# A change to a kernel

A Trainium2 kernel in raw Bass. Each change is traced through the code before it is run; then its result is given, and at the end why.

## The inputs

The reference program's inputs, by name, type and shape:

~~~text
L0_attn_x: float32 [8, 512, 128]
L0_attn_Wq: float32 [128, 128]
L0_attn_bq: float32 [128]
L0_attn_Wk: float32 [128, 128]
L0_attn_bk: float32 [128]
L0_attn_Wv: float32 [128, 128]
L0_attn_bv: float32 [128]
L0_attn_Wp: float32 [128, 128]
L0_attn_bp: float32 [128]
L0_attn_lambda_q1: float32 [8, 1, 8]
L0_attn_lambda_k1: float32 [8, 1, 8]
L0_attn_lambda_q2: float32 [8, 1, 8]
L0_attn_lambda_k2: float32 [8, 1, 8]
L0_ffn_router_weight: float32 [8, 128]
L0_ffn_ff_pre_act_weight: float32 [8, 512, 128]
L0_ffn_gate_weight: float32 [8, 512, 128]
L0_ffn_ff_post_act_weight: float32 [8, 128, 512]
L1_attn_W_K: float32 [16, 64, 128]
L1_attn_W_Q: float32 [16, 64, 128]
L1_attn_W_V: float32 [16, 64, 128]
L1_attn_W_O: float32 [128, 1024]
L1_ffn_router_w: float32 [128, 8]
L1_ffn_router_bias: float32 []
L1_ffn_gate_w: float32 [8, 128, 64]
L1_ffn_up_w: float32 [8, 128, 64]
L1_ffn_down_w: float32 [8, 64, 128]
L1_ffn_s_gate_w: float32 [128, 256]
L1_ffn_s_up_w: float32 [128, 256]
L1_ffn_s_down_w: float32 [256, 128]
~~~

## The kernel

This version passes the check below. Parts that the changes do not touch are left out, as marked.

~~~python
from collections import Counter
import numpy as np
import concourse.bass as bass
from concourse import mybir
from concourse.alu_op_type import AluOpType as ALU
F32 = mybir.dt.float32
F32R = mybir.dt.float32r
BF16 = mybir.dt.bfloat16
I32 = mybir.dt.int32
U32 = mybir.dt.uint32
ACT = mybir.ActivationFunctionType
AX = mybir.AxisListType
NB = 8
NT = 32
E = 8
# ... lines 16 to 40 left out
    def wait_ge(self, sem, value):
        if value > self.seen.get(sem.name, 0):
            self.e.wait_ge(sem, value)
            self.seen[sem.name] = value
class Signal:
    def __init__(self, nc, name, marks, step=1):
        self.sem = nc.alloc_semaphore(name)
        self.marks = list(marks)
        self.value = {m: step * (i + 1) for i, m in enumerate(self.marks)}
        self.no = {m: i for i, m in enumerate(self.marks)}
        self.step = step
        self.n = 0
    def inc(self, *mark):
        assert self.marks[self.n] == mark, (self.sem.name, self.marks[self.n], mark)
        self.n += 1
        return self.sem, self.step
    def at(self, *mark):
        return self.sem, self.value[mark]
# ... lines 59 to 62 left out
    def inc(self):
        self.n += 1
        return self.sem, 1
# ... lines 66 to 71 left out
    def inc(self):
        self.n += 1
        return self.sem, 16
    def at(self, n):
        return self.sem, 16 * n
def schedule():
    units = []
    def add(kind, *key):
        units.append((kind, key))
    def prep(b):
        add("ln", "p", b)
        yield
        add("apply", "p", b)
        yield
        add("turn", b)
# ... lines 87 to 92 left out
        add("q_stack", b)
        yield
        add("k_stack", b)
# ... lines 96 to 99 left out
        add("diff", b)
        yield
        add("at", b)
        yield
        add("op", b)
        yield
    def route(b):
        add("ln", "r", b)
        yield
        add("apply", "r", b)
        yield
        add("rturn", b)
        yield
        add("logits", "r", b)
        yield
        add("likely", "r", b)
        add("top", "r", b)
        yield
        add("chosen", "r", b)
        add("ahead", b)
        yield
        yield
        add("place", b)
        yield
        add("rows_at", b)
        yield
        for t in range(4):
            add("scatter", b, t)
            yield
    def table(h):
        add("table", h)
        yield
    def lead():
        for p in range(2):
            add("weights", p)
            add("rows", p)
            yield
    for x in prep(0):
        pass
    add("lam")
    add("consts")
    add("late")
    for kb in range(4):
        for unit in quarter(0, kb):
            add(*unit)
    add("parts", 0)
    add("shift", 0)
    add("land", 0)
    for kb in range(2):
        for unit in quarter(1, kb):
            add(*unit)
    PREP_AT = (9, 11, 12, 13, 14, 1, 2)
    work, proj, rout = iter(()), iter(()), []
    ready = False
    def route_step():
        while rout:
            if next(rout[0], 0) != 0:
                return
            rout.pop(0)
    for Gr in range(NG):
        b, g = Gr // 4, Gr % 4
        for kb in range(4):
            if Gr == 0 and kb == 0:
                work = prep(1)
            if 4 * g + kb == PREP_AT[0] and b + 2 < NB:
                work = prep(b + 2)
            before = (Gr, kb - 1) if kb else (Gr - 1, 3)
            four = quarter(Gr + 2, kb) if Gr + 2 < NG else []
            if Gr == 0 and kb < 2:
                four = quarter(1, kb + 2) + four
            for n, j in enumerate(JS):
                if n == 3:
                    if Gr < 2 or 4 * g + kb in PREP_AT:
                        next(work, None)
                    if before[0] >= 0:
                        for i in JS:
                            add("pv", *before, i)
                if n < 2:
# ... lines 178 to 196 left out
            if Gr == 0 and kb == 2:
                add("parts", 1)
# ... lines 199 to 208 left out
            if kb == 3 and Gr + 2 < NG:
                add("parts", Gr + 2)
# ... lines 211 to 262 left out
    def prep1(b):
        add("ln", "c", b)
        yield
        add("apply", "c", b)
# ... lines 267 to 275 left out
    def chained(*parts):
        for p in parts:
            yield from p
    side = chained(last_batch(), route(NB - 1), table(1), qk_weights(), capacity())
    add("rows", 2)
    add("weights", 2)
    add("xturn", 0)
    for p in range(NP_):
# ... lines 284 to 300 left out
        if p + 3 < NP_:
            add("rows", p + 3)
# ... lines 303 to 319 left out
    def after_round(k, b):
        if k == 2 and b + 1 < NB:
            add("ln", "c", b + 1)
        if k == 3 and b + 1 < NB:
            add("apply", "c", b + 1)
        if b > 0:
            if k == 5:
                add("ln", "d", b - 1)
            elif k == 6:
                add("apply", "d", b - 1)
# ... lines 330 to 337 left out
    def last_route():
        add("op1", NB - 1)
        yield
        add("ln", "d", NB - 1)
        yield
        add("apply", "d", NB - 1)
# ... lines 344 to 413 left out
def program(nc, T, out):
# ... lines 415 to 419 left out
    PE, DVE, ACTE, POOL, SP = (Engine(e) for e in (nc.tensor, nc.vector, nc.scalar, nc.gpsimd, nc.sync))
    V, S, G, M, Q = nc.vector, nc.scalar, nc.gpsimd, nc.tensor, nc.sync
    def sb(name, shape, dt=F32):
        return nc.alloc_sbuf_tensor(name, shape, dt)
    def dram(name, shape, dt=F32):
        return nc.dram_tensor(name, shape, dt, kind="Internal").ap()
    def whole(t):
        return t[tuple(slice(None) for _ in t.shape)]
    ar1 = sb("ar1", [128, 16384])
    ar1r = nc.alloc_sbuf_tensor_at("ar1r", [128, 16384], F32R, offset=AR1_AT)
    x = sb("x", [128, NT, 128])
    identf = sb("identf", [128, 128])
# ... lines 432 to 438 left out
    lam = sb("lam", [8, 4, 8])
# ... lines 440 to 446 left out
               for i in range(2)]
    bank = [nc.alloc_psum_tensor(f"bank{i}", [128, 512], F32) for i in range(4)]
    pS = [nc.alloc_psum_tensor(f"pS{i}", [128, 1024], F32) for i in range(2)]
    misc = bank[3]
    rt0 = sb("rt0", [128, E])
    cst = sb("cst", [128, 193])
    c_pass, c_row, c_p, c_seg8 = cst[:, 0:35], cst[:, 35:105], cst[:, 105:106], cst[:, 106:138]
    c_steps, c_list = (cst[:, 138:154], cst[:, 154:170]), (cst[:, 170:178], cst[:, 178:186])
    rr = sb("rr", [128, 11, NT, E])
    rd, rp, rsrt, rg, rq, rpx, rsel, rw, rpos, rf0, rf1 = (rr[:, n] for n in range(11))
    re_ = sb("re", [128, 5, E, NT])
    ewm, eg, eq, epos, etmp = (re_[:, n] for n in range(5))
    rsum = sb("rsum", [128, NT + 2, E])
    escan_ = sb("escan", [128, 256])
    escan = escan_[:, :]
    rs8 = sb("rs8", [128, 96])
    tab = sb("tab", [128, 4, NCH[0]])
    r32 = [sb(f"r32_{n}", [128, NT]) for n in range(4)]
    kw_ = [sb(f"kw{n}", [128, NT]) for n in range(2)]
    sidx = [sb(f"sidx{n}", [128, NT], U32) for n in range(2)]
    idx = [sb(f"idx{n}", [128, NT], U32) for n in range(2)]
    widx = [sb(f"widx{h}", [128, NCH[h]], U32) for h in range(2)]
    ridx = [sb(f"ridx{h}", [128, NCH[h] * CH[h] // 128], U32) for h in range(2)]
    segm = sb("segm", [128, 256])
    xs = [sb(f"xs{i}", [128, 4, 128]) for i in range(2)]
    xsT = sb("xsT", [128, 512])
    zrow = sb("zrow", [128, 512])
    wv1, wo1 = sb("wv1", [128, 1024]), sb("wo1", [128, 8, 128])
    gw1, uw1, dw1 = sb("gw1", [128, 768]), sb("uw1", [128, 768]), sb("dw1", [128, 6, 128])
    rt1, rb1 = sb("rt1", [128, E]), sb("rb1", [128, 1])
    nm1, den1, rd1 = (sb(n, [128, 8]) for n in ("nm1", "den1", "rd1"))
    xT4 = sb("xT4", [128, 4096])
    rows_in = [dram(f"rows_in{h}", [E * LIST[h], 128]) for h in range(2)]
    rows_out = [dram(f"rows_out{h}", [ROWS[h] + 1, 128]) for h in range(2)]
# ... lines 481 to 486 stand in the diff
    res = sb("res", [128, 512])
    mx = [sb(f"mx{i}", [128, 16]) for i in range(2)]
    mp = [sb(f"mp{i}", [128, 4, 8]) for i in range(2)]
    mT = [xT4[0:8, 2048 + 512 * i:2560 + 512 * i] for i in range(2)]
    oT = sb("oT", [128, 512])
    rden = sb("rden", [128, 4, 4])
    att = [sb(f"att{i}", [128, 4, 128]) for i in range(2)]
    aT = sb("aT", [128, 512])
    dq = [dram(f"dq{i}", [16, 18, 512]) for i in range(2)]
    dk = [dram(f"dk{i}", [16, 24, 512]) for i in range(2)]
    dm = [dram(f"dm{i}", [8, 512]) for i in range(2)]
    bST = [bank[0][:, :], bank[1][:, :], pS[0][:, 0:512]]
    bS, bO = [pS[0][:, 512:1024], pS[1][:, 0:512], pS[1][:, 512:1024]], bank[2]
    wx_at = [ar1[:, 5632:7168], ar2[:, 0:1536], ar2[:, 2048:3584], ar2[:, 3584:5120]]
    wx = [t.rearrange("p (m f) -> p m f", m=3) for t in wx_at]
    xe = [ar1[:, 256 * i:256 * i + 256].rearrange("p (t d) -> p t d", d=128) for i in range(NWS)]
    xeT = [ar1[:, 1024 + 256 * i:1280 + 256 * i] for i in range(2)]
    hT = [[ar1[:, 2048 + 1024 * i + 256 * f:2304 + 1024 * i + 256 * f] for f in range(4)] for i in range(2)]
    sg = [ar1[:, 4096 + 256 * i:4352 + 256 * i] for i in range(4)]
    eo = [ar1[:, 5120 + 256 * i:5376 + 256 * i] for i in range(2)]
    wx_rows = T["wx"].rearrange("e p m f -> (e p) (m f)")
    row_bank = bank[2]
    pg = [pS[i // 2][:, 512 * (i % 2):512 * (i % 2) + 512] for i in range(4)]
    po = [bank[0], bank[1]]
    gat = [[ar2[:, 6656 + 256 * i + 128 * n:6784 + 256 * i + 128 * n] for n in range(2)] for i in range(NGR)]
    wqk = [res[:, :], oT[:, :]] + [att[i][:, :, :].rearrange("p t d -> p (t d)") for i in range(2)]
    zT = ar2[:, 0:4096].rearrange("p (r n) -> p r n", r=8)
    v1 = [ar1[:, 4096 * i:4096 * i + 4096].rearrange("p (k f) -> p k f", k=4) for i in range(2)]
    yT = [[ar1[:, 8192 + 1024 * i + 512 * a:8704 + 1024 * i + 512 * a] for a in range(2)] for i in range(2)]
    pr_ = [ar1[:, 10240 + 512 * i:10752 + 512 * i] for i in range(7)] + [ar2[:, 7680:8192]]
    pT = [ar1[:, 13824:16384], ar2[:, 4096:6656]]
    pT4 = [t.rearrange("p (k n) -> p k n", k=4) for t in pT]
    tbank = [bank[0], bank[1]]
    sr = [ar1[:, 768 * i:768 * i + 768] for i in range(2)]
    aa = [ar1[:, 2048 + 768 * i:2816 + 768 * i] for i in range(2)]
    aaT = [ar1[:, 4096 + 768 * i:4864 + 768 * i].rearrange("p (c n) -> p c n", c=6) for i in range(2)]
    xin = T["x"].rearrange("(t p) d -> p t d", p=128)
    oview = out.rearrange("(t p) d -> p t d", p=128)
    def B4(b):
        return slice(4 * b, 4 * b + 4)
    def over(a, b):
        return a[:, B4(b), None].broadcast_to([128, 4, E])
    def flat(a, b):
        return a[:, B4(b), :].rearrange("p t e -> p (t e)")
    def every(a):
        return a[:, :, None].broadcast_to([128, E, NT])
    def by_expert(a):
        return a.rearrange("p t e -> p e t")
    c_pe, c_dve, c_act, c_pool = (Chain(nc, n) for n in ("own_pe", "own_dve", "own_act", "own_pool"))
    BY_ACT = ("turn", "shift", "at", "rturn", "place", "turn1", "rturn1")
    BY_DVE = ("q", "k", "v", "lam", "fin", "op", "logits", "table", "hit", "more", "tied", "heads", "op1", "down")
    misc_uses = []
    for kind, key in order:
        if kind == "k" and key == (0,):
            continue
        if kind == "v1" and (key[2] == 0 or key[0] > 0):
            misc_uses.append(("v1", *key))
        elif kind == "turn4":
            misc_uses.append(("turn4", *key))
        elif kind in BY_ACT or kind in BY_DVE:
            misc_uses.append((kind, *key))
    s_full = Signal(nc, "misc_full", misc_uses)
    s_mact = Signal(nc, "misc_by_act", [m for m in misc_uses if m[0] in BY_ACT or m[0] == "turn4"
                                        or (m[0] == "v1" and m[3] == 1)])
    s_mdve = Signal(nc, "misc_by_dve", [m for m in misc_uses if m[0] in BY_DVE or (m[0] == "v1" and m[3] == 0)])
    misc_before = dict(zip(misc_uses[1:], misc_uses))
    def misc_free(*use):
        if use not in misc_before:
            return s_full.sem, 0
        was = misc_before[use]
        return (s_mact if was in s_mact.value else s_mdve).at(*was)
# ... lines 558 to 563 stand in the diff
    s_xb = Signal(nc, "x_plus_bias", of("turn"))
    s_hi = Signal(nc, "qk_high", of("q", "k"))
    s_k0 = Signal(nc, "k_first", [(0,)])
    s_kfree = Signal(nc, "k_first_read", [(0,)])
    s_nlv = Signal(nc, "lam_exp", [("dve",)])
    s_lam = Signal(nc, "lam_act", [("act",)])
    s_sc = Signal(nc, "scores", of("scores"))
    s_mx = Signal(nc, "maxima", of("scores"))
    s_mp = Signal(nc, "max_parts", of("parts"))
    s_st = Signal(nc, "scores_turned", of("exp"))
    s_ex = Signal(nc, "exps", of("exp"))
    s_pv = Signal(nc, "pv", of("pv"))
    s_oT = Signal(nc, "o_taken", of("take"))
    s_diff = Signal(nc, "differences", of("diff"))
    s_lexp = Signal(nc, "logits_exp", of("logits"))
    s_eq = Signal(nc, "top_scan", of("chosen"))
    s_gt = Signal(nc, "top_counts", of("chosen"))
    s_sel = Signal(nc, "selected", of("chosen"))
    s_sum = Signal(nc, "sums", of("ahead"))
    s_f = Signal(nc, "first_second", of("place"))
    s_pick = Signal(nc, "row_numbers", [(b, n) for (b,) in of("place") for n in range(2)])
    s_red = Signal(nc, "row_sums", [(b, n) for (b,) in of("rows_at") for n in range(2)])
    s_sidx = Signal(nc, "row_index", of("rows_at"))
    s_tab = Signal(nc, "table", of("table"))
    s_xet = Signal(nc, "rows_turned", of("xturn"))
    s_xeT = Signal(nc, "rows_taken", of("xturn"))
    s_hid = Signal(nc, "hidden", of("hidden"))
    s_silu = Signal(nc, "silu", of("hidden"))
    s_hm = Signal(nc, "hidden_times", of("hidden"))
    s_out = Signal(nc, "outward", of("outward"))
    s_eo = Signal(nc, "rows_ready", of("outward"))
    s_try = Signal(nc, "counts", [(bit,) for bit in BITS] + [("more",)])
    s_tied = Signal(nc, "ties", [("eq",)])
    s_idx = Signal(nc, "kept_rows", [("idx",), ("w",)])
# ... lines 598 to 622 left out
    a_ones, a_zq = Load(nc, "a_ones"), Load(nc, "a_zq")
# ... lines 624 to 635 left out
    def st_done(b):
        return s_st.at(4 * b + 3, 3, 3)
# ... lines 638 to 649 left out
    def sync_program():
        def load(sem, dst, src):
            Q.dma_start(dst, src).then_inc(*sem.inc())
        def begin():
            load(a_x[0], x[:, 0:4, :], xin[:, 0:4, :])
            for dst, src in ((w0, "W0"), (bqk, "bqk"), (bvp, "bvp"), (lam, "lam")):
                load(a_w0, whole(dst), T[src])
            for i in range(2):
                load(a_zq, dq[i][:, 16:18, :], T["zeros"].rearrange("h (c n) -> h c n", c=2))
            load(a_x[1], x[:, 4:8, :], xin[:, 4:8, :])
        def late():
# ... lines 661 to 664 left out
            load(a_rt, rt0[:, :], T["rt0"])
            load(a_cst, cst[:, :], T["cst"])
            for t_, n in ((wv1, "wv1"), (wo1, "wo1"), (gw1, "gw1"), (uw1, "uw1"), (dw1, "dw1"), (rt1, "rt1"),
                          (rb1, "rb1")):
                load(a_w1, whole(t_), T[n])
        def qk_weights(a):
# ... lines 671 to 676 left out
            load(a_wqk, wqk[a], T["wqk1"][a])
        def q_rows(b):
# ... lines 679 to 685 left out
        def k_rows(b):
# ... lines 687 to 702 left out
        def clear(b, half):
            SP.wait_ge(*s_id.at("zrow"))
            h, at = (1, 0) if b == NB - 1 else (0, 512 * b)
            rows = rows_in[h].rearrange("(e n) d -> e n d", e=E)[4 * half:4 * half + 4, at:at + 512, :]
            Q.dma_start(rows.rearrange("e (p r) d -> p e (r d)", p=128),
                        zrow[:, None, :].broadcast_to([128, 4, 512])).then_inc(*a_zero[b].inc())
# ... lines 709 to 720 left out
        mine = {"late": late, "q": q_rows, "k": k_rows, "shift": shift, "clear": clear,
                "outward": outward, "wqk": qk_weights, "down": down}
        for kind, key in order:
            if kind in mine:
                mine[kind](*key)
        for b in range(NB):
            SP.wait_ge(*a_out[b].at(1))
    def tensor_program():
        def turned(srcs, use):
            PE.wait_ge(*misc_free(*use))
            PE.wait_ge(*s_id.at("identf"))
            for t, s in enumerate(srcs):
                ins = M.transpose(misc[:, 128 * t:128 * t + 128], s, identf[:, :])
            ins.then_inc(*s_full.inc(*use))
        def turn(b):
            PE.wait_ge(*s_norm.at("p", b))
            turned([xn[:, t, :] for t in range(4)], ("turn", b))
        def q_rows(b):
            PE.wait_ge(*s_mact.at("turn", b))
            PE.wait_ge(*a_w0.at(4))
            PE.wait_ge(*misc_free("q", b))
            M.matmul(misc[:, :], w0[:, 0, :], xnT[b % 2][:, :], start=True, stop=True).then_inc(*s_full.inc("q", b))
        def k_rows(b):
            if b == 0:
                M.matmul(bank[0][:, :], w0[:, 1, :], xnT[0][:, :], start=True, stop=True).then_inc(*s_k0.inc(0))
                return
            PE.wait_ge(*misc_free("k", b))
            M.matmul(misc[:, :], w0[:, 1, :], xnT[b % 2][:, :], start=True, stop=True).then_inc(*s_full.inc("k", b))
        def v_rows(b):
            i = b % 2
            PE.wait_ge(*misc_free("v", b))
            for t in range(4):
                ins = M.matmul(misc[:, 128 * t:128 * t + 128], xnT[i][:, 128 * t:128 * t + 128], w0[:, 2, :],
                               start=True, stop=True)
            ins.then_inc(*s_full.inc("v", b))
        def lam_():
            PE.wait_ge(*s_nlv.at("dve"))
            PE.wait_ge(*s_id.at("ones"))
            PE.wait_ge(*misc_free("lam"))
# ... lines 760 to 766 stand in the diff
            if n >= 3:
                PE.wait_ge(*s_mx.at(*s_mx.marks[n - 3]))
            M.matmul(bS[n % 3], qst[b % 2][rows, i, 128 * qb:128 * qb + 128], kst[b % 2][rows, i, :], start=True,
                     stop=True).then_inc(*s_sc.inc(Gr, c))
        def shift(Gr):
            i = Gr % 2
            PE.wait_ge(*s_mp.at(Gr))
            PE.wait_ge(*misc_free("shift", Gr))
            PE.wait_ge(*s_id.at("identf"))
            for q in range(4):
                ins = M.transpose(misc[0:8, 128 * q:128 * q + 128], mp[i][:, q, :], identf[:, :])
# ... lines 778 to 784 stand in the diff
                PE.wait_ge(*s_ex.at(*s_ex.marks[n - 3]))
            if n == 0:
                PE.wait_ge(*s_kfree.at(0))
            M.matmul(bST[n % 3], kst[b % 2][rows, i, 128 * kb:128 * kb + 128], qst[b % 2][rows, i, :], start=True,
                     stop=True).then_inc(*s_st.inc(Gr, kb, j))
        def pv(Gr, kb, j):
            b, g = Gr // 4, Gr % 4
            PE.wait_ge(*s_mdve.at("v", b))
            if Gr:
                PE.wait_ge(*s_oT.at(Gr - 1))
            PE.wait_ge(*s_ex.at(Gr, kb, j))
            M.matmul(bO[32 * j:32 * j + 32, :], vst[b % 2][:, kb, 4 * g + j, :], pt[s_pv.no[Gr, kb, j] % NPT],
                     start=(kb == 0), stop=(kb == 3)).then_inc(*s_pv.inc(Gr, kb, j))
        def fin(Gr):
            PE.wait_ge(*s_oT.at(Gr))
            turned([oT[:, 128 * t:128 * t + 128] for t in range(4)], ("fin", Gr))
        def at(b):
            PE.wait_ge(*s_diff.at(b))
            turned([att[b % 2][:, t, :] for t in range(4)], ("at", b))
        def op(b):
            PE.wait_ge(*s_mact.at("at", b))
            PE.wait_ge(*misc_free("op", b))
            for t in range(4):
                ins = M.matmul(misc[:, 128 * t:128 * t + 128], aT[:, 128 * t:128 * t + 128], w0[:, 3, :],
                               start=True, stop=True)
            ins.then_inc(*s_full.inc("op", b))
        def rturn(b):
            PE.wait_ge(*s_norm.at("r", b))
            turned([xs[b % 2][:, t, :] for t in range(4)], ("rturn", b))
        def logits(stage, b):
            if stage == "r":
                PE.wait_ge(*s_mact.at("rturn", b))
                PE.wait_ge(*a_rt.at(1))
                xT, w = xsT[:, :], rt0
# ... lines 819 to 826 left out
        def place(b):
# ... lines 828 to 831 left out
            PE.wait_ge(*s_id.at("ustrict"))
# ... lines 833 to 841 left out
        def xturn(p):
# ... lines 843 to 848 left out
            for t in range(w // 128):
                ins = M.transpose(row_bank[:, 128 * t:128 * t + 128], xe[p % NWS][:, t, :], identf[:, :])
# ... lines 851 to 916 left out
        def scores1(u):
# ... lines 918 to 925 left out
            for a in range(2):
                head = slice(64 * a, 64 * a + 64)
                M.matmul(pS[s][:, 512 * a:512 * a + w], yT[i][0][head, 128 * qb:128 * qb + 128],
                         yT[i][1][head, 0:w], start=True, stop=True).then_inc(*s_s1.inc(u, a))
        def turnp(u, a):
# ... lines 931 to 937 left out
            for t in range(qb + 1):
                at_ = 128 * (qb - t if a else t)
                ins = M.transpose(tbank[a][:, at_:at_ + 128], pr_[pi][:, 128 * t:128 * t + 128], identf[:, :])
# ... lines 941 to 988 left out
        def turn4(t):
# ... lines 990 to 996 left out
            for c in range(4):
                ins = M.transpose(bank[2][:, 128 * c:128 * c + 128], aa[i][:, 128 * c:128 * c + 128], identf[:, :])
            ins.then_inc(*s_t4.inc(t))
            PE.wait_ge(*misc_free("turn4", t))
            for c in range(2):
                ins = M.transpose(misc[:, 128 * c:128 * c + 128], aa[i][:, 512 + 128 * c:640 + 128 * c], identf[:, :])
# ... lines 1003 to 1011 left out
        mine = {"turn": turn, "q": q_rows, "k": k_rows, "v": v_rows, "lam": lam_, "scores": scores, "shift": shift,
# ... lines 1013 to 1017 left out
        for kind, key in order:
            if kind in mine:
                mine[kind](*key)
    def scalar_program():
        def turn(b):
            ACTE.wait_ge(*s_full.at("turn", b))
            if b >= 2:
                ACTE.wait_ge(*s_full.at("v", b - 2))
            S.copy(xnT[b % 2][:, :], misc[:, :]).then_inc(*s_mact.inc("turn", b))
        def q_rows(b):
# ... lines 1028 to 1032 left out
        def k_rows(b):
# ... lines 1034 to 1047 left out
        def lam_():
            ACTE.wait_ge(*c_dve_lam)
            S.activation(lamw[:, 20:22], lamw[:, 18:20], ACT.Exp).then_inc(*s_lam.inc("act"))
        def consts():
            ACTE.wait_ge(*s_id.at("zrow"))
            for h in range(2):
                S.dma_start(rows_out[h][ROWS[h]:ROWS[h] + 1, :], zrow[0:1, 0:128]).then_inc(*a_zr.inc())
# ... lines 1055 to 1060 left out
        def exp_(Gr, kb, j):
            n = s_st.no[Gr, kb, j]
            ACTE.wait_ge(*s_st.at(Gr, kb, j))
# ... lines 1064 to 1069 left out
        def at(b):
            ACTE.wait_ge(*s_full.at("at", b))
            if b:
                ACTE.wait_ge(*s_full.at("op", b - 1))
            S.copy(aT[:, :], misc[:, :]).then_inc(*s_mact.inc("at", b))
# ... lines 1075 to 1165 left out
        mine = {"turn": turn, "q": q_rows, "k": k_rows, "lam": lam_, "consts": consts, "shift": shift,
# ... lines 1167 to 1170 left out
        for kind, key in order:
            if kind in mine:
                mine[kind](*key)
    c_dve_lam = (nc.alloc_semaphore("lam_min"), 1)
    LN_SET = {"p": 0, "c": 0, "r": 1, "d": 1}
    def vector_program():
        def after():
            DVE.wait_ge(*c_dve.last())
        def ln(stage, b):
# ... lines 1180 to 1190 left out
        APPLIED = {("p", b): ("turn", b) for b in range(NB)} | {("c", b): ("turn1", b) for b in range(NB)}
        xn_users = [APPLIED[k] for k in of("apply") if k in APPLIED]
        def apply(stage, b):
# ... lines 1194 to 1212 left out
                                      ALU.subtract, ALU.mult)
            ins.then_inc(*s_norm.inc(stage, b))
        def low_part(what, b, src):
            n = "qk".index(what)
            DVE.wait_ge(*s_hi.at(what, b))
            ins = V.scalar_tensor_tensor(qkp[n][:, 1, :].bitcast(F32R), src[:, :], bqk[:, n:n + 1], qkp[n][:, 0, :],
                                         ALU.add, ALU.subtract)
            ins.then_inc(*(s_kfree.inc(0) if (what, b) == ("k", 0) else s_mdve.inc(what, b)))
        def q_rows(b):
            low_part("q", b, misc)
        def k_rows(b):
            low_part("k", b, misc if b else bank[0])
        def v_rows(b):
            i = b % 2
            DVE.wait_ge(*s_full.at("v", b))
            DVE.wait_ge(*s_id.at(f"v{i}"))
            if b >= 2:
                DVE.wait_ge(*pv_done(b - 2))
            V.tensor_tensor(vst[i][:, :, :, 0:8], misc[:, :].rearrange("p (t h d) -> p t h d", t=4, h=16),
                            bvp[:, 0, :].rearrange("p (h d) -> p h d", d=8)[:, None, :, :]
                            .broadcast_to([128, 4, 16, 8]), ALU.add).then_inc(*s_mdve.inc("v", b))
        def lam_():
            DVE.wait_ge(*a_w0.at(4))
            V.tensor_tensor(lamw[:, 0:16].rearrange("p (a d) -> p a d", a=2), lam[:, 0:4:2, :], lam[:, 1:4:2, :],
                            ALU.mult).then_inc(*c_dve.inc())
            after()
            V.tensor_reduce(lamw[:, 16:18], lamw[:, 0:16].rearrange("p (a d) -> p a d", a=2), AX.X,
                            ALU.add).then_inc(*c_dve.inc())
            after()
            V.tensor_scalar(lamw[:, 18:20], lamw[:, 16:18], 5.0, None, ALU.min).then_inc(*c_dve_lam)
            DVE.wait_ge(*s_lam.at("act"))
            V.tensor_tensor(lamw[:, 22:23], lamw[:, 20:21], lamw[:, 21:22], ALU.subtract).then_inc(*c_dve.inc())
            after()
            V.tensor_scalar(lamw[:, 23:24], lamw[:, 22:23], 0.8, -1.0 / 8, ALU.add,
                            ALU.mult).then_inc(*s_nlv.inc("dve"))
# ... lines 1248 to 1253 stand in the diff
            V.memset(rsum[:, 0, :], 0.0)
            V.memset(rsum[:, 29, :], 0.0).then_inc(*s_seg.inc("seg"))
        def scores(Gr, c):
            n = s_sc.no[Gr, c]
            col = 4 * (2 * (c // 8) + c % 2) + c % 8 // 2
            DVE.wait_ge(*s_sc.at(Gr, c))
            if Gr >= 2:
                DVE.wait_ge(*s_mp.at(Gr - 2))
            V.tensor_reduce(mx[Gr % 2][:, col:col + 1], bS[n % 3], AX.X, ALU.max,
                            negate=True).then_inc(*s_mx.inc(Gr, c))
        def fin(Gr):
            b, g = Gr // 4, Gr % 4
            mvw = misc[:, :].rearrange("p (t j c) -> p t j c", t=4, j=4)
            DVE.wait_ge(*s_full.at("fin", Gr))
            V.reciprocal(rden[:, :, :], mvw[:, :, :, 8]).then_inc(*c_dve.inc())
            after()
            if b >= 2:
                DVE.wait_ge(*s_full.at("at", b - 2))
            V.tensor_tensor(att[b % 2][:, :, 32 * g:32 * g + 32].rearrange("p t (j d) -> p t j d", j=4),
                            mvw[:, :, :, 0:8], rden[:, :, :, None].broadcast_to([128, 4, 4, 8]),
                            ALU.mult).then_inc(*s_mdve.inc("fin", Gr))
        def diff(b):
            i = b % 2
            DVE.wait_ge(*s_mdve.at("fin", 4 * b + 3))
            DVE.wait_ge(*s_mdve.at("lam"))
            V.scalar_tensor_tensor(att[i][:, :, 0:64], att[i][:, :, 64:128], nlv[:, 0:1], att[i][:, :, 0:64],
                                   ALU.mult, ALU.add).then_inc(*s_diff.inc(b))
        def op(b):
            DVE.wait_ge(*s_full.at("op", b))
            DVE.wait_ge(*s_xb.at(b))
            V.tensor_tensor(x[:, B4(b), :], misc[:, :].rearrange("p (t d) -> p t d", t=4), x[:, B4(b), :],
                            ALU.add).then_inc(*s_mdve.inc("op", b))
        def logits(stage, b):
            lg = misc[:, 0:32].rearrange("p (t e) -> p t e", e=E)
# ... lines 1288 to 1512 left out
        def soft(u):
            w = 128 * (UNITS[u][2] + 1)
            DVE.wait_ge(*s_id.at("mask"))
# ... lines 1516 to 1526 left out
            V.reciprocal(rd1[:, c:c + 2], den1[:, c:c + 2]).then_inc(*s_r1.inc(u))
        def turnp(u, a):
            if a == 0:
                return
            qb, i, w = UNITS[u][2], (u // 4) % 2, 128 * (UNITS[u][2] + 1)
            DVE.wait_ge(*s_t1.at(u, 1))
            V.tensor_copy(pT4[i][:, 3 - qb:4, w:w + 128],
                          tbank[1][:, 0:w].rearrange("p (t n) -> p t n", n=128)).then_inc(*s_td.inc(u, 1))
        def op1(b):
            xt = x[:, B4(b), :]
            DVE.wait_ge(*s_full.at("op1", b))
            V.tensor_tensor(xt, misc[:, :].rearrange("p (t d) -> p t d", t=4), xt,
                            ALU.add).then_inc(*s_mdve.inc("op1", b))
        def weigh1(b):
            B = B4(b)
            DVE.wait_ge(*s_sel.at("d", b))
            V.tensor_tensor(rq[:, B, :], rp[:, B, :], rsel[:, B, :], ALU.mult).then_inc(*c_dve.inc())
            after()
            V.tensor_reduce(r32[0][:, B], rq[:, B, :], AX.X, ALU.add).then_inc(*c_dve.inc())
            after()
            V.tensor_scalar(r32[1][:, B], r32[0][:, B], 1e-20, None, ALU.add).then_inc(*c_dve.inc())
            after()
            V.reciprocal(r32[2][:, B], r32[1][:, B]).then_inc(*c_dve.inc())
            after()
            V.tensor_tensor(rw[:, B, :], rq[:, B, :], over(r32[2], b), ALU.mult).then_inc(*s_w1.inc(b))
        def gate2(t):
            i = t % 2
            DVE.wait_ge(*s_gs.at(t))
            if t >= 2:
                DVE.wait_ge(*s_full.at("turn4", t - 2))
            V.tensor_tensor(aa[i][:, 0:512], pS[i][:, 512:1024], sr[i][:, 0:512], ALU.mult).then_inc(*s_gm.inc(t))
            DVE.wait_ge(*s_gs2.at(t))
            V.tensor_tensor(aa[i][:, 512:768], bank[i][:, 256:512], sr[i][:, 512:768],
                            ALU.mult).then_inc(*s_gm2.inc(t))
        def down(t):
            DVE.wait_ge(*s_full.at("down", t))
            V.tensor_tensor(x[:, t, :], misc[:, 256:384], x[:, t, :], ALU.add).then_inc(*s_mdve.inc("down", t))
        mine = {"ln": ln, "apply": apply, "q": q_rows, "k": k_rows, "v": v_rows, "lam": lam_, "consts": consts,
                "scores": scores, "fin": fin, "diff": diff, "op": op, "logits": logits, "likely": likely,
                "bias": bias, "top": top, "chosen": chosen, "place": place, "rows_at": rows_at, "table": table,
                "hidden": hidden, "outward": outward, "weigh": weigh, "try": try_, "hit": hit_, "over": over_,
                "more": more, "tied": tied, "keep": keep, "back": back, "share": share, "combine": combine,
                "v1": v1_, "heads": heads, "soft": soft, "norm": norm, "turnp": turnp, "op1": op1,
                "weigh1": weigh1, "gate2": gate2, "down": down}
        for kind, key in order:
            if kind in mine:
                mine[kind](*key)
    def pool_program():
        def after():
            POOL.wait_ge(*c_pool.last())
        def begin():
            G.memset(identf[:, :], 0.0).then_inc(*s_id.inc("zero_id"))
            G.memset(onesf[:, :], 1.0).then_inc(*s_id.inc("ones"))
            G.memset(mhalf[:, :], -0.5).then_inc(*s_id.inc("half"))
# ... lines 1581 to 1596 stand in the diff
                            pattern=[[-1, 128]], channel_multiplier=1).then_inc(*s_id.inc("mask"))
            G.affine_select(out=ustrict[:, :], in_=onesf[:, :], compare_op=ALU.is_gt, fill=0.0, base=0,
                            pattern=[[1, 128]], channel_multiplier=-1).then_inc(*s_id.inc("ustrict"))
            G.memset(warm[:, :], 0.0).then_inc(*s_id.inc("warm"))
            G.memset(zrow[:, :], 0.0).then_inc(*s_id.inc("zrow"))
        def ln(stage, b):
            mv, ve, rstd = ln_sets[LN_SET[stage]][1:4]
            POOL.wait_ge(*s_var.at(stage, b))
            POOL.wait_ge(*s_id.at("half"))
            G.tensor_scalar(ve[:, :], mv[:, :, 1], LN_EPS, None, ALU.add).then_inc(*c_pool.inc())
            after()
            G.tensor_tensor(rstd[:, :], ve[:, :], mhalf[:, 0:4], ALU.pow).then_inc(*s_rstd.inc(stage, b))
            if (stage, b) == ("p", 0):
                ones_of_v()
        def turn(b):
            POOL.wait_ge(*s_norm.at("p", b))
            POOL.wait_ge(*a_w0.at(4))
            G.tensor_tensor(x[:, B4(b), :], x[:, B4(b), :], bvp[:, 1, :][:, None, :].broadcast_to([128, 4, 128]),
                            ALU.add).then_inc(*s_xb.inc(b))
        def q_stack(b):
# ... lines 1617 to 1622 stand in the diff
            for a in range(2):
                for n in range(2):
                    at_, rows = 64 * a + 16 * n, 18 if n else 16
                    G.dma_start(qst[i][at_:at_ + rows, :, :], heads[a][0:rows]).then_inc(*a_qs[i].inc())
        def k_stack(b):
            i = b % 2
            POOL.wait_ge(*a_dk[i].at(3 * (b // 2 + 1)))
            if b >= 2:
                POOL.wait_ge(*st_done(b - 2))
            heads = dk[i].bitcast(F32R).rearrange("(i a) c n -> a c i n", a=2)
            for a in range(2):
                for n in range(2):
                    at_ = 64 * a + 16 * n
                    G.dma_start(kst[i][at_:at_ + 16, :, :], heads[a][8 * n:8 * n + 16]).then_inc(*a_ks[i].inc())
        def parts(Gr):
            i = Gr % 2
            mv_ = mx[i][:, :].rearrange("p (j q) -> p q j", j=4)
            POOL.wait_ge(*s_mx.at(Gr, 14))
            if Gr >= 2:
                POOL.wait_ge(*s_full.at("shift", Gr - 2))
            G.tensor_copy(mp[i][:, :, 0:4].bitcast(F32R), mv_).then_inc(*c_pool.inc())
            after()
            G.tensor_tensor(mp[i][:, :, 4:8].bitcast(F32R), mv_, mp[i][:, :, 0:4],
                            ALU.subtract).then_inc(*s_mp.inc(Gr))
        def land(Gr):
            b, g, i = Gr // 4, Gr % 4, Gr % 2
            POOL.wait_ge(*a_dm[i].at(Gr // 2 + 1))
            if b >= 2:
                POOL.wait_ge(*st_done(b - 2))
            heads = dm[i].bitcast(F32R).rearrange("(c i a) n -> a c i n", c=2, a=2)
            for a in range(2):
                G.dma_start(qst[b % 2][64 * a + 32:64 * a + 34, 2 * g:2 * g + 2, :],
                            heads[a]).then_inc(*a_ms[i].inc())
        def chosen(stage, b):
            B, K = B4(b), (2 if stage == "r" else 4)
            POOL.wait_ge(*s_eq.at(stage, b))
            G.tensor_tensor(rpx[:, B, :], rpx[:, B, :], over(r32[3], b), ALU.add).then_inc(*c_pool.inc())
            after()
            G.tensor_scalar(rpx[:, B, :], rpx[:, B, :], K + 0.5, None, ALU.is_lt).then_inc(*c_pool.inc())
            after()
            G.tensor_tensor(rq[:, B, :], rpx[:, B, :], rq[:, B, :], ALU.mult).then_inc(*c_pool.inc())
            after()
            G.tensor_tensor(rsel[:, B, :], rg[:, B, :], rq[:, B, :], ALU.add).then_inc(*s_sel.inc(stage, b))
        def ahead(b):
# ... lines 1667 to 1670 left out
            for t in range(4):
                if t:
                    after()
                ins = G.tensor_tensor(sums[:, t + 1, :], sums[:, t, :], rsel[:, 4 * b + t, :], ALU.add)
                ins.then_inc(*(c_pool.inc() if t < 3 else s_sum.inc(b)))
        def place(b):
# ... lines 1677 to 1681 left out
            G.tensor_tensor(rd[:, B, :], rpos[:, B, :], c_list[h][:, None, :].broadcast_to([128, 4, E]),
                            ALU.add).then_inc(*c_pool.inc())
            after()
            G.tensor_tensor(rg[:, B, :], rf0[:, B, :], rd[:, B, :], ALU.mult).then_inc(*s_pick.inc(b, 0))
            G.tensor_tensor(rq[:, B, :], rf1[:, B, :], rd[:, B, :], ALU.mult).then_inc(*s_pick.inc(b, 1))
        def rows_at(b):
            for n in range(2):
                POOL.wait_ge(*s_red.at(b, n))
                ins = G.tensor_scalar(sidx[n][:, B4(b)], r32[n][:, B4(b)], 0.0, None, ALU.add)
            ins.then_inc(*s_sidx.inc(b))
        def scatter(b, t):
# ... lines 1693 to 1696 left out
            for n in range(2):
                G.indirect_dma_start(
                    rows_in[h], bass.IndirectOffsetOnAxis(ap=sidx[n][:, 4 * b + t:4 * b + t + 1], axis=0),
                    xs[b % 2][:, t, :], None).then_inc(*a_sc[sc_ring(b)].inc())
        def rows(p):
# ... lines 1702 to 1713 left out
            for j in range(per):
                G.indirect_dma_start(
# ... lines 1716 to 1718 left out
        def weights(p):
# ... lines 1720 to 1723 left out
            else:
                POOL.wait_ge(*pv_done(NB - 1 if i > 1 else NB - 2))
                POOL.wait_ge(*st_done(NB - 2))
            G.indirect_dma_start(
                wx_at[i], None, wx_rows,
                bass.IndirectOffsetOnAxis(ap=widx[h][:, n:n + 1], axis=0)).then_inc(*a_wx[i].inc())
        def fetch(b, t, n):
            h = int(b == NB - 1)
            if b:
                POOL.wait_ge(*s_comb.at(b - 1, t))
            else:
                POOL.wait_ge(*pv_done(NB - 1))
            POOL.wait_ge(*a_zr.at(2))
            POOL.wait_ge(*s_idx.at("idx"))
            if h:
                POOL.wait_ge(*a_eo[0].at((NP_ + 1) // 2))
                POOL.wait_ge(*a_eo[1].at(NP_ // 2))
            else:
                POOL.wait_ge(*a_eo[0].at((NCH[0] + 1) // 2))
                POOL.wait_ge(*a_eo[1].at(NCH[0] // 2))
            G.indirect_dma_start(
                gat[t][n], None, rows_out[h],
                bass.IndirectOffsetOnAxis(ap=idx[n][:, 4 * b + t:4 * b + t + 1],
                                          axis=0)).then_inc(*a_ga[t].inc())
        def norm(u):
            w, c = 128 * (UNITS[u][2] + 1), 2 * (u % 4)
            POOL.wait_ge(*s_r1.at(u))
            for a in range(2):
                p = pr_[(2 * u + a) % NP][:, 0:w]
                G.tensor_scalar(p, p, rd1[:, c + a:c + a + 1], 1.0, ALU.mult, ALU.mult).then_inc(*s_p1.inc(u, a))
        def gate2(t):
            POOL.wait_ge(*s_gm.at(t))
            POOL.wait_ge(*s_w1.at(t // 4))
            av = aa[t % 2][:, 0:512].rearrange("p (e n) -> p e n", e=E)
            G.tensor_tensor(av, av, rw[:, t, :][:, :, None].broadcast_to([128, E, 64]),
                            ALU.mult).then_inc(*s_aw.inc(t))
        begin()
        mine = {"ln": ln, "turn": turn, "consts": consts, "q_stack": q_stack, "k_stack": k_stack, "parts": parts,
                "land": land, "chosen": chosen, "ahead": ahead,
                "place": place, "rows_at": rows_at, "scatter": scatter, "rows": rows, "weights": weights,
                "fetch": fetch, "norm": norm, "gate2": gate2}
        for kind, key in order:
            if kind in mine:
                mine[kind](*key)
    sync_program()
    tensor_program()
    scalar_program()
    vector_program()
    pool_program()
def layout(inputs):
    f = {k: np.asarray(v) for k, v in inputs.items()}
    c = np.ascontiguousarray
    r = {}
    r["x"] = c(f["L0_attn_x"].reshape(4096, 128))
    r["W0"] = c(np.stack([f["L0_attn_W" + n].T for n in "qkvp"], axis=1))
    r["bqk"] = c(np.stack([f["L0_attn_bq"], f["L0_attn_bk"]], axis=1))
    r["bvp"] = c(np.broadcast_to(np.stack([f["L0_attn_bv"], f["L0_attn_bp"]])[None], (128, 2, 128)))
    r["lam"] = c(np.stack([f["L0_attn_lambda_" + n][:, 0, :] for n in ("q1", "k1", "q2", "k2")], axis=1))
    r["rt0"] = c(f["L0_ffn_router_weight"].T)
    r["wx"] = c(np.stack([f["L0_ffn_ff_pre_act_weight"].transpose(0, 2, 1), f["L0_ffn_gate_weight"].transpose(0, 2, 1),
                          f["L0_ffn_ff_post_act_weight"].reshape(8, 128, 4, 128).transpose(0, 3, 2, 1)
                          .reshape(8, 128, 512)], axis=2))
    r["wqk1"] = c(np.concatenate([f["L1_attn_W_" + n].reshape(1024, 128).T.reshape(128, 2, 512).transpose(1, 0, 2)
                                  for n in "QK"]))
    r["wv1"] = c(f["L1_attn_W_V"].reshape(1024, 128).T)
    r["wo1"] = c(f["L1_attn_W_O"].T.reshape(8, 128, 128).transpose(1, 0, 2))
    for n, m in (("gw1", "gate_w"), ("uw1", "up_w")):
        r[n] = c(np.concatenate([f["L1_ffn_" + m].transpose(1, 0, 2).reshape(128, 512), f["L1_ffn_s_" + m]], axis=1))
    r["dw1"] = c(np.concatenate([f["L1_ffn_down_w"].reshape(512, 128), f["L1_ffn_s_down_w"]])
                 .reshape(6, 128, 128).transpose(1, 0, 2))
    r["ones"] = np.ones((2, 4096), np.float32)
    r["zeros"] = np.zeros((16, 1024), np.float32)
    r["rt1"] = c(f["L1_ffn_router_w"])
    r["rb1"] = c(np.broadcast_to(f["L1_ffn_router_bias"], (128, 1)))
# ... lines 1798 to 1805 left out
def kernel(**inputs):
# ... lines 1807 to 1810 left out
    T = {n: nc.dram_tensor("in_" + n, a.shape, mybir.dt.from_np(a.dtype), kind="ExternalInput").ap()
         for n, a in arrays.items()}
    out = nc.dram_tensor("out", (4096, 128), F32, kind="ExternalOutput").ap()
    program(nc, T, out)
    r = run_bass_kernel_spmd(nc, [{"in_" + n: a for n, a in arrays.items()}], core_ids=[0])
    return r.results[0]["out"].reshape(8, 512, 128)
~~~

## The check

Each version is built for the chip and then run in the instruction-level simulator with its race detector on. The run must end, and the outputs must be finite and agree with the reference within bounds. A version can fail by a data race, a semaphore race, a deadlock, NaN or inf, wrong values, a read of memory that it has not written, or a refusal by the build. The simulator fills memory that was never written with NaN and refuses most reads of bytes that still belong to an earlier tile. The race detector takes semaphore waits and drains, with what follows from them, as order. Queue order serves between TensorE's matmuls and transposes, except in the row-tile case below; on another engine it does not order a compute instruction's write after an earlier compute instruction's read, whatever the distance. It also counts as data races, when nothing orders them, two engines on one PSUM bank and 32-partition quadrant, reads included; two matmuls from different row tiles of one tiling mode into one bank and quadrant; and two Pool instructions in which different Q7 cores both read or both write the same 16 partitions, the cores being counted from each operand's start partition. A wait on an engine's compute instruction covers its earlier compute instructions. Most reads of SBUF or PSUM bytes last written under another tensor's name are refused, padding included.

## Change 1, to the kernel above

~~~diff
--- before.py
+++ after.py
@@ -481,6 +481,8 @@
     ab = ar1r[:, :].rearrange("p (r s i n) -> p r s i n", r=2, s=2, i=8)
     qst = [ab[:, i, 0] for i in range(2)]
     kst = [ab[:, i, 1] for i in range(2)]
+    def zero_rows(i, a):
+        return ar1r[64 * a + 32:64 * a + 64, 8192 * i:8192 * i + 8192].bitcast(F32)
     vst = [ar2[:, 2048 * i:2048 * i + 2048].rearrange("p (k h c) -> p k h c", k=4, h=16) for i in range(2)]
     pt = [ar2[:, 4096 + 512 * i:4096 + 512 * i + 512] for i in range(NPT)]
     qkp = [xT4[:, 1024 * i:1024 * i + 1024].rearrange("p (a n) -> p a n", a=2) for i in range(2)]
@@ -558,6 +560,8 @@
     s_id = Signal(nc, "consts", [(n,) for n in ("zero_id", "ones", "half", "identf", "v0z", "v0",
                                                 "v1z", "v1", "mask0", "mask", "ustrict", "warm", "zrow")])
     s_seg = Signal(nc, "segments", [("seg",)])
+    s_zd = Signal(nc, "zero_rows_by_dve", [(0,), (1,)])
+    s_zp = Signal(nc, "zero_rows_by_pool", [(0,), (1,)])
     s_var = Signal(nc, "variance", of("ln"))
     s_rstd = Signal(nc, "rstd", of("ln"))
     s_norm = Signal(nc, "normed", of("apply"))
@@ -760,7 +764,7 @@
             M.matmul(misc[:, 0:1], onesf[0:8, :], lamw[:, 23:24], start=True, stop=True).then_inc(*s_full.inc("lam"))
         def scores(Gr, c):
             b, i, qb, a = Gr // 4, 2 * (Gr % 4) + c // 8, c % 8 // 2, c % 2
-            n, rows = s_sc.no[Gr, c], slice(64 * a, 64 * a + 34)
+            n, rows = s_sc.no[Gr, c], slice(64 * a, 64 * a + 64)
             PE.wait_ge(*a_qs[b % 2].at(4 * (b // 2 + 1)))
             PE.wait_ge(*a_ks[b % 2].at(4 * (b // 2 + 1)))
             PE.wait_ge(*a_ones.at(4))
@@ -778,7 +782,7 @@
             ins.then_inc(*s_full.inc("shift", Gr))
         def exp_(Gr, kb, j):
             b, i, a = Gr // 4, 2 * (Gr % 4) + j // 2, j % 2
-            n, rows = s_st.no[Gr, kb, j], slice(64 * a, 64 * a + 34)
+            n, rows = s_st.no[Gr, kb, j], slice(64 * a, 64 * a + 64)
             PE.wait_ge(*a_ones.at(4))
             PE.wait_ge(*a_ms[Gr % 2].at(2 * (Gr // 2 + 1)))
             if n >= 3:
@@ -1248,6 +1252,8 @@
             DVE.wait_ge(*s_full.at("lam"))
             V.tensor_copy(nlv[:, :], misc[:, 0:1]).then_inc(*s_mdve.inc("lam"))
         def consts():
+            for i in range(2):
+                V.memset(zero_rows(i, 0), 0.0).then_inc(*s_zd.inc(i))
             V.memset(segm[:, :], 1.0).then_inc(*c_dve.inc())
             after()
             V.memset(segm[:, 0:256:NT], 0.0)
@@ -1581,16 +1587,19 @@
             POOL.wait_ge(*s_id.at("zero_id"))
             G.affine_select(out=identf[:, :], in_=identf[:, :], compare_op=ALU.not_equal, fill=1.0, base=0,
                             pattern=[[-1, 128]], channel_multiplier=1).then_inc(*s_id.inc("identf"))
-            for i in range(2):
-                for a in range(2):
-                    G.dma_start(kst[i][64 * a + 32:64 * a + 34, :, :],
-                                T["ones"].bitcast(F32R).rearrange("p (i n) -> p i n", i=8)).then_inc(*a_ones.inc())
         def ones_of_v():
             for i in range(2):
                 G.memset(ar2[:, 2048 * i:2048 * i + 2048], 0.0).then_inc(*s_id.inc(f"v{i}z"))
                 POOL.wait_ge(*s_id.at(f"v{i}z"))
                 G.memset(vst[i][:, :, :, 8:9], 1.0).then_inc(*s_id.inc(f"v{i}"))
         def consts():
+            for i in range(2):
+                G.memset(zero_rows(i, 1), 0.0).then_inc(*s_zp.inc(i))
+                POOL.wait_ge(*s_zd.at(i))
+                POOL.wait_ge(*s_zp.at(i))
+                for a in range(2):
+                    G.dma_start(kst[i][64 * a + 32:64 * a + 34, :, :],
+                                T["ones"].bitcast(F32R).rearrange("p (i n) -> p i n", i=8)).then_inc(*a_ones.inc())
             G.memset(maskf[:, :], 0.0).then_inc(*s_id.inc("mask0"))
             POOL.wait_ge(*s_id.at("mask0"))
             G.affine_select(out=maskf[:, 384:512], in_=maskf[:, 384:512], compare_op=ALU.is_ge, fill=NEG, base=0,
@@ -1617,6 +1626,9 @@
             i = b % 2
             POOL.wait_ge(*a_dq[i].at(2 * (b // 2 + 1)))
             POOL.wait_ge(*a_zq.at(2))
+            if b < 2:
+                POOL.wait_ge(*s_zd.at(b))
+                POOL.wait_ge(*s_zp.at(b))
             if b >= 2:
                 POOL.wait_ge(*st_done(b - 2))
             heads = dq[i].bitcast(F32R).rearrange("(i a) c n -> a c i n", a=2)
~~~

### Trace

1. Hunks in order.
   - Hunk 1 adds `zero_rows(i, a)`: partitions 64a+32..64a+63 and columns 8192i..8192i+8191 of `ar1r`, seen as F32.
   - Hunk 2 adds signals `s_zd` and `s_zp`, with marks (0,) and (1,), so values 1 and 2.
   - Hunks 3 and 4 widen the matmul rows in `scores` and `exp_` from 34 to 64 per half `a`.
   - Hunk 5 puts two DVE memsets, `zero_rows(0,0)` and `zero_rows(1,0)`, at the head of DVE `consts`.
   - Hunk 6 moves the four ones DMAs into `kst` from Pool `begin` to Pool `consts`, behind two Pool memsets of `zero_rows(i,1)` and waits on `s_zd` and `s_zp`.
   - Hunk 7 adds waits on `s_zd.at(b)` and `s_zp.at(b)` to Pool `q_stack` for b < 2.

2. Geometry of `zero_rows`. `ab` splits 16384 columns as r=2, s=2, i=8, n=512, so r has stride 8192 and s has stride 4096. `zero_rows(i, a)` therefore covers both `qst[i]` and `kst[i]` on its 32 partitions: 32..63 for a=0 and 96..127 for a=1. The size is 32 KiB per partition inside an existing tensor, so no space is added. The bytes are written under the name `ar1r`, the same tensor that `qst` and `kst` view, so the name matches.

3. Do the 64-row reads find all rows written? For a=0, rows 0..31 come from the stacks. In `q_stack`, n=0 writes 16 rows from 0 and n=1 writes 18 rows from 16, that is 16..33. In `k_stack`, n=0 and n=1 write 0..15 and 16..31. Rows 32..33 of `kst` come from the ones DMA, and rows 34..63 from the memset. For a=1 the same holds 64 partitions higher. Every row has a writer, and zeros in rows 34..63 add zero to the product. Contraction rows 0..63 and 64..127 are sound row groups.

4. Are the memsets ordered before the narrower writes on top of them? The ones DMA waits for both `s_zd.at(i)` and `s_zp.at(i)`. For `q_stack(0)`, rows 32..33 and 96..97 of `qst` overlap the memsets, so the waits of hunk 7 are what orders them. `land` writes the same rows and is issued by Pool after those waits. PE `scores` waits on `a_qs`, `a_ks` and `a_ones.at(4)`, which follow the memsets. As data order the design holds, provided the waits can be met.

5. Can they be met? The position of `consts` in Pool's stream decides it. In `schedule`, `for x in prep(0): pass` runs first, then `add("lam")`, `add("consts")`, `add("late")`. `prep` adds ln, apply and turn, then, past six lines left out, `add("q_stack", b)` and `add("k_stack", b)` at the generator's own indentation.

6. Could the hidden lines 87 to 92 end `prep` and start another function holding `q_stack`? `PREP_AT` has seven entries, each of which advances `work = prep(...)` once. Steps for ln, apply, turn, q_stack and k_stack leave two for the q, k and v units that six lines can hold. Also, `quarter(0, kb)` is added right after `late`, and its scores need `a_qs[0].at(4)`, which only `q_stack(0)` raises. The printed code thus places `q_stack(0)` before `consts`. Lines 344 to 413 are not shown and could touch the order; nothing printed says so.

7. Pool's stream by hand. `begin()` issues the memsets of identf and the rest and no longer touches `kst`. Then the loop `for kind, key in order: if kind in mine: mine[kind](*key)` runs: ln("p",0), which also calls `ones_of_v`; turn(0); q_stack(0). Inside `q_stack(0)` there are waits on `a_dq[0].at(2)` and `a_zq.at(2)`, both raised elsewhere. Then `b < 2` holds, so `POOL.wait_ge(*s_zd.at(0))` waits for value 1 and `POOL.wait_ge(*s_zp.at(0))` waits for value 1.

8. Who raises `s_zp`? The only increment is `G.memset(zero_rows(i, 1), 0.0).then_inc(*s_zp.inc(i))` in Pool's `consts`, later in the same instruction stream. The Trainium skill's architecture page gives each engine its own instruction stream and program counter, so a wait at the front of Pool's stream holds everything behind it. Pool stands at value 0 with the increment behind it. Does the wrapper drop the wait? `if value > self.seen.get(sem.name, 0)` compares 1 with 0, so the wait is emitted. Nothing else can raise that semaphore.

9. Is `s_zd` also stuck? DVE reaches `consts` after `lam`. That chain runs DVE, ACT, then PE `matmul(misc[:, 0:1]...)`, and its printed waits are on `s_nlv`, `ones` and `misc_free`, none of which needs `q_stack`. So `s_zd` reaches 2 and only `s_zp` is stuck. PE then waits on `a_qs[0]`, and the run never ends.

10. For b=1 the wait would be harmless: `prep(1)` starts at Gr 0, after `consts`. Only the b=0 trip puts the wait ahead of its increment.

11. Legality of the new operands. The memsets write 4-byte zeros to SBUF from DVE and Pool, at start partitions 32 and 96, with 32 partitions each. Neither has an input. Whether the builder objects to F32-written bytes that an F32R matmul later reads is not shown; the Trainium skill does not say. The two Pool memsets touch distinct columns, so the Pool-core overlap rule is not met.

12. Waits that moved with the ones DMAs: the old DMAs in `begin` had none of their own, and `a_ones` still totals 4. PE's `a_ones.at(4)` is only reachable once `consts` runs, which adds to the stall without forming a new cycle.

13. Weighing. The self-wait in `q_stack(0)` on a signal that Pool raises only in its later `consts` is certain on every schedule, with no timing involved. A builder refusal over the F32 view is only a possibility without support on the page. The forecast is that Pool stops at `s_zp` value 0 and the kernel deadlocks.

Verdict before the run: it deadlocks (chance of passing: 3 in 100).

### Result

The version deadlocked.

~~~text
DeadlockException: Deadlock detected!
simulate(): machine quiescent with 17 timeline(s) still parked — deadlock:
  core 0 I-10154: parked on SemWait { wait: SyncWait { sync_type: semaphore, id: 107, ant_name: Some("consts"), wait_mode: sem_ge_imm, wait_value: Some(13), wait_reg: None }, receive_overhead_ns: 4 }
  core 0 I-14069: parked on SemWait { wait: SyncWait { sync_type: semaphore, id: 120, ant_name: Some("scores"), wait_mode: sem_ge_imm, wait_value: Some(1), wait_reg: None }, receive_overhead_ns: 7 }
  core 0 I-20189: parked on SemWait { wait: SyncWait { sync_type: semaphore, id: 110, ant_name: Some("zero_rows_by_pool"), wait_mode: sem_ge_imm, wait_value: Some(1), wait_reg: None }, receive_overhead_ns: 8 }
[cut]
~~~

## Trying a fix

Step 8 found this fault: I-20189 is parked on `zero_rows_by_pool` for value 1, the wait in `q_stack(0)`. `consts` 13 and `scores` 1 follow from it. The Pool memsets must precede the unit loop, fenced for the Q7 cores. The message is cut.

~~~diff
--- before.py
+++ after.py
@@ -1582,4 +1582,7 @@
             POOL.wait_ge(*c_pool.last())
         def begin():
+            for i in range(2):
+                G.memset(zero_rows(i, 1), 0.0).then_inc(*s_zp.inc(i))
+            POOL.wait_ge(*s_zp.at(1))
             G.memset(identf[:, :], 0.0).then_inc(*s_id.inc("zero_id"))
             G.memset(onesf[:, :], 1.0).then_inc(*s_id.inc("ones"))
@@ -1595,5 +1598,4 @@
         def consts():
             for i in range(2):
-                G.memset(zero_rows(i, 1), 0.0).then_inc(*s_zp.inc(i))
                 POOL.wait_ge(*s_zd.at(i))
                 POOL.wait_ge(*s_zp.at(i))
~~~

Pool now raises `s_zp` to 2 before `q_stack(0)`, and DVE reaches `s_zd` without it. These memsets start at partition 96, so core 0 writes partitions that core 6 writes in full-height instructions. Coming first, with a wait on value 2 before `identf`, they meet no unordered Pool write. The marks still total two. Left-out lines on early uses of `ar1` and the F32 zeros read as F32R remain the risk, which weighs less than the closed cycle. Chance of passing: 86 in 100.

The patched version passed the check.

The pass confirms that the self-wait is gone and the check reported no race; it was not run on a chip. The patch cures the fault, but Pool's `identf` now waits behind both large memsets. The fence and the memset move were not tested apart. "must precede the unit loop" is too strong: preceding the wait in `q_stack(0)` is enough, with waits that order the memsets against the full-height Pool instructions both before and after them. That DVE gets through `lam` rested partly on left-out lines.

## Why change 1 failed

The deciding rule comes from the code, together with the Trainium skill's architecture page: each engine has its own instruction stream and program counter, so an increment issued behind a wait on the same engine cannot satisfy it. Before the change, `q_stack(0)` waited only on the DMA signals `a_dq[0]` and `a_zq`, and the ones DMAs stood in `begin()` with no memset to follow. A chip's Pool would hang at the same wait (not run).

The trace in hindsight. The forecast was right. Steps 7 and 8 decided it.

Step 11 is false in its reason: "touch distinct columns, so the Pool-core overlap rule is not met". The check's rule names partitions and cores, without exempting columns. The two memsets agree because both start at partition 96. It also omitted their neighbour: `turn` starts at 0, so core 6 writes 96..111, where the first memset uses core 0, with no printed Pool wait on `s_xb` between. That race is likely, not run. The patched version issues both memsets before any other Pool instruction in `begin()` and waits for `s_zp` at 2 ahead of `identf`.

Steps 5 and 6 rested on left-out lines, and the result supports the order. DVE, likely the one parked on `scores`, bears out step 9's `s_zd`.

To carry over. When a wait is added to an engine's early unit on a signal that the same engine raises, walk that engine's unit order for the first trip and confirm that the increment is issued before the wait. Then compare the start partition of each added or moved Pool instruction with those of all Pool instructions that no wait orders against it, adjacent or not.
